# A change to a kernel

A Trainium2 kernel in Tile. Each change is traced through the code before it is run; then its result is given, and at the end why.

## The inputs

From the reference program:

~~~python
kernel_name = 'mk_adaln_attn_ffn_d1_seqx_r4_ac83b5'
~~~

The reference program's inputs, by name, type and shape:

~~~text
x: float32 [2, 1024, 256]
cond_8: float32 [2, 8]
L0_cond_W_base: float32 [256, 256]
L0_cond_b_base: float32 [256]
L0_cond_As: float32 [8, 16, 256]
L0_cond_Bs: float32 [8, 256, 16]
L0_attn_in_proj_w: float32 [1024, 256]
L0_attn_out_proj_w: float32 [256, 512]
L0_attn_conv_w_f: float32 [512, 4]
L0_attn_conv_b_f: float32 [512]
L0_attn_x_proj_w_f: float32 [48, 512]
L0_attn_dt_proj_w_f: float32 [512, 16]
L0_attn_dt_proj_b_f: float32 [512]
L0_attn_A_log_f: float32 [512, 16]
L0_attn_D_f: float32 [512]
L0_attn_conv_w_r: float32 [512, 4]
L0_attn_conv_b_r: float32 [512]
L0_attn_x_proj_w_r: float32 [48, 512]
L0_attn_dt_proj_w_r: float32 [512, 16]
L0_attn_dt_proj_b_r: float32 [512]
L0_attn_A_log_r: float32 [512, 16]
L0_attn_D_r: float32 [512]
L0_cond2_weight: float32 [8, 256, 256]
L0_cond2_mask: float32 [256, 256]
L0_cond2_bias: float32 [256]
L0_ffn_Wg: float32 [256, 8]
L0_ffn_bg: float32 [8]
L0_ffn_W1: float32 [8, 256, 1024]
L0_ffn_W2: float32 [8, 1024, 256]
L0_ffn_W3: float32 [8, 256, 1024]
~~~

## The kernel

This version passes the check below. Parts that the changes do not touch are left out, as marked.

~~~python
from contextlib import ExitStack
from functools import partial
import concourse.bass as bass
import concourse.tile as tile
from concourse import mybir
from concourse.bass import ds, ts
from concourse.masks import make_identity, make_upper_triangular
from concourse._compat import with_exitstack
F32 = mybir.dt.float32
BF16 = mybir.dt.bfloat16
I32 = mybir.dt.int32
AF = mybir.ActivationFunctionType
ALU = mybir.AluOpType
AX = mybir.AxisListType
PSUM = bass.MemoryType.PSUM
P = 128
B, L, DM = 2, 1024, 256
NT = B * L
DI, NS, DTR, DC = 512, 16, 16, 4
NE, HF = 8, 1024
TC = 512
KD = DM // P
KI = DI // P
KH = HF // P
NCH = L // TC
PADX = DC - 1
QW = 32
NI = P // QW
NG = NS // NI
NQ = DI // QW
LORA_SCALE = 2.0
NTC = NT // TC
NTT = NT // P
NBLK = 2 * NTT + NE - 1
FIRST = 8
WBUFS = 3
ROW_B, ROW_C, ROW_DT, XROWS = 0, 32, 64, 80
# ... lines 38 to 61 left out
):
    nc = tc.nc
    const = ctx.enter_context(tc.tile_pool(name="const", bufs=1))
    ident = const.tile([P, P], F32, name="ident")
    make_identity(nc, ident)
    xT = const.tile([P, KD, NT], F32, name="xT")
    xT_src = xT_in.rearrange("(k p) t -> p k t", p=P)
    wbotT = const.tile([P, B, KD, DM], F32, name="wbotT")
    c2_bias_sb = const.tile([P, KD], F32, name="c2_bias_sb")
    moe_dram = ctx.enter_context(tc.tile_pool(name="moe_dram", bufs=1, space=bass.MemoryType.DRAM))
    yrows = moe_dram.tile([NT + P, DM], F32, name="yrows")
    xrows = moe_dram.tile([NT + P, DM], F32, name="xrows")
    xrows0 = moe_dram.tile([L, DM], F32, name="xrows0")
    in_eff = const.tile([P, B, KD, 2 * DI], F32, name="in_eff")
    xp = const.tile([P, KI, L + 2 * PADX], F32, name="xp")
    wg_sb = const.tile([P, KD, NE], F32, name="wg_sb")
    bg_sb = const.tile([P, NE], F32, name="bg_sb")
    logits = const.tile([P, NTT, NE], F32, name="logits")
    consumed = const.tile([P, NE], F32, name="consumed")
    eid = const.tile([P, WBUFS + NBLK], F32, name="eid")
    ctl = const.tile([P, 2, NBLK], I32, name="ctl")
    pair = ctx.enter_context(tc.tile_pool(name="pair", bufs=2))
    small = ctx.enter_context(tc.tile_pool(name="small", bufs=2))
    mamba = ExitStack()
    dram = mamba.enter_context(tc.tile_pool(name="dram", bufs=2, space=bass.MemoryType.DRAM))
    mconst = mamba.enter_context(tc.tile_pool(name="mconst", bufs=1))
    in_bias = mconst.tile([P, 2 * KI], F32, name="in_bias")
    dirs = []
    for tag, (conv_w, conv_b, xprojT, dtprojT, dt_b, a_log, d_skip) in (("f", dir_f), ("r", dir_r)):
        dirs.append(
            dict(
                conv_w=mconst.tile([P, KI, DC], F32, name=f"conv_w_{tag}"),
                conv_b=mconst.tile([P, KI], F32, name=f"conv_b_{tag}"),
                xprojT=mconst.tile([P, KI, XROWS], F32, name=f"xprojT_{tag}"),
                dtprojT=mconst.tile([XROWS, DI], F32, name=f"dtprojT_{tag}"),
                dt_b=mconst.tile([P, KI], F32, name=f"dt_b_{tag}"),
                a=mconst.tile([P, NQ, NG], F32, name=f"a_{tag}"),
                d=mconst.tile([P, KI], F32, name=f"d_{tag}"),
                ddiag=mconst.tile([P, KI, P], F32, name=f"ddiag_{tag}"),
# ... lines 101 to 115 left out
    def ready_dir(rev):
        w = dirs[rev]
        nc.scalar.activation(w["a"], w["a"], AF.Exp)
        nc.gpsimd.tensor_scalar(w["a"], w["a"], -1.0, None, ALU.mult)
        for d in range(KI):
            nc.gpsimd.tensor_scalar(w["ddiag"][:, d, :], ident, w["d"][:, d : d + 1], None, ALU.mult)
    cdiag = mconst.tile([P, KI, DC, P], F32, name="cdiag")
    def conv_diagonals(rev, d):
        for k in range(DC):
            nc.gpsimd.tensor_scalar(
                cdiag[:, d, k, :], ident, dirs[rev]["conv_w"][:, d, k : k + 1], None, ALU.mult
            )
    with (
        tc.tile_pool(name="fold_sb", bufs=1) as fsb,
        tc.tile_pool(name="c2", bufs=1) as c2,
        tc.tile_pool(name="fold_ps", bufs=2, space=PSUM) as fps,
    ):
        w_baseT_sb = fsb.tile([P, KD, DM], F32, name="w_baseT_sb")
        asT_sb = fsb.tile([P, KD, P], F32, name="asT_sb")
        bsT_sb = fsb.tile([P, DM], F32, name="bsT_sb")
        crow_sb = fsb.tile([P, B], F32, name="crow_sb")
        b_base_sb = fsb.tile([P, KD], F32, name="b_base_sb")
        in_projT_sb = fsb.tile([P, KD, 2 * DI], F32, name="in_projT_sb")
# ... lines 139 to 152 left out
        as_ps = fps.tile([P, DM], F32, tag="w", name="as_ps")
        for k in range(KD):
            nc.tensor.transpose(as_ps[:, ts(k, P)], asT_sb[:, k, :], ident)
        as_sb = fsb.tile([P, DM], F32, name="as_sb")
        nc.vector.tensor_copy(as_sb, as_ps)
        bsT_w = fsb.tile([P, B, DM], F32, name="bsT_w")
        w_eff = fsb.tile([P, B, KD, DM], F32, name="w_eff")
        def effective(b):
# ... lines 161 to 163 left out
            for m in range(KD):
                pw = fps.tile([P, DM], F32, tag="w", name=f"pw_{b}_{m}")
# ... lines 166 to 174 left out
        def effective_in(b, n):
            for k in range(KD):
                pe = fps.tile([P, DI], F32, tag="e", name=f"pe_{b}_{k}_{n}")
                for m in range(KD):
                    nc.tensor.matmul(
                        pe,
                        w_eff[:, b, m, ts(k, P)],
                        in_projT_sb[:, m, ts(n, DI)],
                        start=(m == 0),
                        stop=(m == KD - 1),
                    )
                nc.vector.tensor_copy(in_eff[:, b, k, ts(n, DI)], pe)
        def bias_in(n):
            pib = fps.tile([P, KI], F32, tag="w", name=f"pib_{n}")
            for m in range(KI):
                for k in range(KD):
                    nc.tensor.matmul(
                        pib[:, m : m + 1],
                        in_projT_sb[:, k, ds(n * DI + m * P, P)],
                        b_base_sb[:, k : k + 1],
                        start=(k == 0),
                        stop=(k == KD - 1),
                    )
            nc.vector.tensor_copy(in_bias[:, ts(n, KI)], pib)
# ... lines 199 to 207 left out
        c2_w_sb = c2.tile([P, NE, KD, DM], F32, name="c2_w_sb")
        c2_m_sb = c2.tile([P, KD, DM], F32, name="c2_m_sb")
        y_sb = c2.tile([P, B * NE], F32, name="y_sb")
# ... lines 211 to 228 left out
    out_projT_sb = mconst.tile([P, KI, DM], F32, name="out_projT_sb")
# ... lines 230 to 240 left out
    fold = mconst.tile([P, QW], F32, name="fold")
# ... lines 242 to 245 left out
    hpool = mamba.enter_context(tc.tile_pool(name="hpool", bufs=4, **own))
    ring = mamba.enter_context(tc.tile_pool(name="ring", bufs=3, **own))
    ps_b = mamba.enter_context(tc.tile_pool(name="ps_b", bufs=1, space=PSUM, **own))
    ps_a = mamba.enter_context(tc.tile_pool(name="ps_a", bufs=2, space=PSUM, **own))
    ps_y = mamba.enter_context(tc.tile_pool(name="ps_y", bufs=1, space=PSUM, **own))
    ps_m = mamba.enter_context(tc.tile_pool(name="ps_m", bufs=1, space=PSUM, **own))
# ... lines 252 to 258 left out
    def bank(name):
        turn_no[0] += 1
        if starting and turn_no[0] % 3:
            return ps_a.tile([P, TC], F32, tag="da", name=name)
        return ps_m.tile([P, TC], F32, tag="mm", name=name)
    nc.gpsimd.memset(xp[:, :, 0:PADX], 0.0)
    nc.gpsimd.memset(xp[:, :, PADX + L : L + 2 * PADX], 0.0)
    def project(ps, b, m, cols):
        for k in range(KD):
            nc.tensor.matmul(
                ps, in_eff[:, b, k, ts(m, P)], xT[:, k, cols], start=(k == 0), stop=(k == KD - 1)
            )
    def step(product, act=(), hold=1, vector=(), pool=(), then=()):
        return dict(
            product=product,
            act=list(act),
            hold=hold,
            vector=list(vector),
            pool=list(pool),
            then=list(then),
        )
    def step_in(b, c, m):
        box = {}
        def product():
            box["ps"] = bank(f"px_{b}_{c}_{m}")
            project(box["ps"], b, m, ds(b * L + c * TC, TC))
        def evict():
            nc.scalar.activation(
                xp[:, m, ds(PADX + c * TC, TC)],
                box["ps"],
                AF.Identity,
                bias=in_bias[:, m : m + 1],
            )
        return step(product, [evict])
    szs = {}
    def step_gate(i, m):
        b, rev, c = order[i]
        box = {}
        def product():
            if m == 0:
                szs[i] = pair.tile([P, KI, TC], F32, tag="sz", name=f"sz_{i}")
            box["ps"] = bank(f"pz_{i}_{m}")
            project(box["ps"], b, KI + m, ds(b * L + c * TC, TC))
        def evict():
            nc.scalar.activation(
                szs[i][:, m, :], box["ps"], AF.Identity, bias=in_bias[:, KI + m : KI + m + 1]
            )
        return step(product, [evict])
    blocks = {}
    def steps_prepare(i):
        b, rev, c = order[i]
        w = dirs[rev]
        nm = f"{b}_{rev}_{c}"
        blk = blocks[i] = {}
        blk["xc"] = xc = pair.tile([P, KI, TC], F32, tag="xc", name=f"xc_{nm}")
        out = []
        def conv(d):
            box = {}
            def product():
                box["ps"] = bank(f"pcv_{nm}_{d}")
                for k in range(DC):
                    off = c * TC + (2 * PADX - k if rev else k)
                    nc.tensor.matmul(
                        box["ps"],
                        cdiag[:, d, k, :],
                        xp[:, d, ds(off, TC)],
                        start=(k == 0),
                        stop=(k == DC - 1),
                    )
            def evict():
                done = nc.scalar.activation(
                    xc[:, d, :],
                    box["ps"],
                    AF.Silu if starting else AF.Identity,
                    bias=w["conv_b"][:, d : d + 1],
                )
                if starting and d == KI - 1:
                    exp_and_log_after(done)
            return step(product, [evict])
        def exp_and_log_after(done):
            with tc.issue_after(done.ins):
                nc.scalar.preload_act_table_set("natural_log_exp_and_others")
        def silu(v, tag):
            box = {}
            def act1():
                box["e"] = small.tile([P, TC], F32, tag=tag, name=f"silu_{tag}_{nm}")
                nc.scalar.activation(box["e"], v, AF.Exp, scale=-1.0)
            def act2():
                nc.scalar.activation(box["e"], box["e"], AF.Ln, bias=1.0)
            def act3():
                nc.scalar.activation(box["e"], box["e"], AF.Exp, scale=-1.0)
            def multiply():
                nc.gpsimd.tensor_tensor(v, v, box["e"], ALU.mult)
                blk["silus"] = blk.get("silus", 0) + 1
            return [act1, act2, act3], multiply
        def also(st, acts, multiply):
            st.setdefault("also", []).append(step(None, acts, pool=[multiply]))
        def x_proj():
            box = {}
            def product():
                assert starting or blk["silus"] >= (KI + 2 if rev else KI)
                box["ps"] = bank(f"pd_{nm}")
                for k in range(KI):
                    nc.tensor.matmul(
                        box["ps"][0:XROWS, :],
                        w["xprojT"][:, k, :],
                        xc[:, k, :],
                        start=(k == 0),
                        stop=(k == KI - 1),
                    )
            def evict():
                blk["xdbl"] = small.tile([XROWS, TC], F32, tag="xdbl", name=f"xdbl_{nm}")
                nc.scalar.copy(blk["xdbl"], box["ps"][0:XROWS, :])
            def write_c():
                blk["crow"] = dram.tile([NI, NG * TC], F32, tag="crow", name=f"crow_{nm}")
                nc.sync.dma_start(
                    blk["crow"].rearrange("i (s t) -> (i s) t", s=NG),
                    blk["xdbl"][ROW_C : ROW_C + NS, :],
                )
            def read_c(s):
                if s == 0:
                    blk["c4"] = pair.tile([P, NG, TC], F32, tag="c4", name=f"c4_{nm}")
                nc.sync.dma_start(
                    blk["c4"][:, s, :],
                    blk["crow"][:, ts(s, TC)].unsqueeze(1).to_broadcast([NI, QW, TC]),
                )
            reads = [partial(read_c, s) for s in range(NG)]
            return step(product, [evict], then=[write_c, None, *reads])
        def delta(d):
            box = {}
            def product():
                box["ps"] = bank(f"pt_{nm}_{d}")
                nc.tensor.matmul(
                    box["ps"],
                    w["dtprojT"][ROW_DT : ROW_DT + DTR, ts(d, P)],
                    blk["xdbl"][ROW_DT : ROW_DT + DTR, :],
                    start=True,
                    stop=True,
                )
                if d == 0:
                    blk["rows"] = dram.tile([2, DI, TC], F32, tag="rows", name=f"rows_{nm}")
            def tile_(tag):
                box[tag] = small.tile([P, TC], F32, tag=tag, name=f"{tag}_{nm}_{d}")
                return box[tag]
            bias = w["dt_b"][:, d : d + 1]
            adder = nc.vector if starting and d < 2 else nc.gpsimd
            def evict1():
                nc.scalar.activation(tile_("dt"), box["ps"], AF.Relu, bias=bias)
            def evict2():
                nc.scalar.activation(tile_("ev"), box["ps"], AF.Abs, bias=bias)
            def act1():
                nc.scalar.activation(box["ev"], box["ev"], AF.Exp, scale=-1.0)
            def act2():
                nc.scalar.activation(tile_("u"), box["ev"], AF.Identity, bias=1.0)
            def act3():
                nc.scalar.activation(tile_("av"), box["u"], AF.Ln)
            def act4():
                nc.scalar.activation(box["u"], box["u"], AF.Identity, bias=-1.0)
            def add1():
                adder.tensor_tensor(box["ev"], box["ev"], box["u"], ALU.subtract)
            def add2():
                adder.tensor_tensor(box["av"], box["av"], box["ev"], ALU.add)
            def add3():
                adder.tensor_tensor(box["dt"], box["dt"], box["av"], ALU.add)
            def add4():
                adder.tensor_tensor(box["u"], box["dt"], xc[:, d, :], ALU.mult)
            def write1():
                nc.sync.dma_start(blk["rows"][0, ts(d, P), :], box["dt"])
            def write2():
                blk["wrote"] = nc.sync.dma_start(blk["rows"][1, ts(d, P), :], box["u"])
                blk["written"] = d + 1
# ... lines 430 to 437 left out
        if not starting:
            tags = ("ev", "u", "av", "dt")
            for d, tag in enumerate(tags):
                acts, multiply = silu(xc[:, d, :], tag)
                out[d]["act"] += acts
                out[d]["pool"].append(multiply)
                if rev and d in (1, 2):
                    also(out[d], *silu(szs[i][:, d - 1, :], tags[d - 1]))
            out[-1]["hold"] = len(out[-1]["act"])
        if i + 1 < nblk and order[i + 1][1] != rev:
            out[-1]["pool"] += [partial(conv_diagonals, 1 - rev, d) for d in range(KI)]
        out.append(x_proj())
        if rev:
            for d in (2, 3):
# ... lines 452 to 457 left out
        def product():
            assert (i, KI - 1) in taken
            box["ps"] = bank(f"po_{i}_{m}")
            for k in range(KI):
                nc.tensor.matmul(
                    box["ps"],
                    out_projT_sb[:, k, ts(m, P)],
                    ysums[c][:, k, :],
                    start=(k == 0),
                    stop=(k == KI - 1),
                )
        def evict():
            x_m = xT[:, m, ds(b * L + c * TC, TC)]
            nc.vector.tensor_tensor(x_m, x_m, box["ps"], ALU.add)
        return step(product, hold=0, vector=[evict])
    taken = set()
    states, ysums, hbs, spreads, das, quads = {}, {}, {}, {}, {}, {}
    def broadcast_b(i):
        b4 = blocks[i]["b4"] = ps_b.tile([P, NG, TC], F32, tag="b4", name=f"b4_{i}")
        for s in range(NG):
            nc.tensor.matmul(
                b4[:, s, :],
                sel[:, s].rearrange("n i c -> n (i c)"),
                blocks[i]["xdbl"][ROW_B : ROW_B + NS, :],
                start=True,
                stop=True,
            )
    def spread(j):
        i, g = divmod(j, NQ)
        rows = blocks[i]["rows"]
        assert blocks[i].get("written", 0) > g // NI, (i, g)
        out = []
        for w, tag in enumerate(("dt4", "dtx4")):
            t = ring.tile([P, TC], F32, tag=tag, name=f"{tag}_{j}")
            nc.sync.dma_start(
                t, rows[w, ts(g, QW), :].unsqueeze(0).to_broadcast([NI, QW, TC])
            )
            out.append(t)
        spreads[j] = out
    def decay(j, s):
        if j >= total:
            return
        i, g = divmod(j, NQ)
        da = das[j, s] = ps_a.tile([P, TC], F32, tag="da", name=f"da_{j}_{s}")
        a = dirs[order[i][1]]["a"]
        nc.scalar.activation(da, spreads[j][0], AF.Exp, scale=a[:, g, s : s + 1])
    def inject(j):
        i, g = divmod(j, NQ)
        b, rev, c = order[i]
        if i % NCH == 0 and g == 0:
            states[b, rev] = small.tile([P, NQ, NG], F32, tag="state", name=f"state_{i}")
        hb = hbs[j] = hpool.tile([P, NG, TC], F32, tag="hb", name=f"hb_{j}")
        nc.vector.tensor_tensor(
            hb,
            spreads[j][1].unsqueeze(1).to_broadcast([P, NG, TC]),
            blocks[i]["b4"],
            ALU.mult,
        )
    def scan(j, s):
        i, g = divmod(j, NQ)
        b, rev, c = order[i]
        turned = -1 if rev else 1
        h_s = hbs[j][:, s, ::turned]
        nc.vector.tensor_tensor_scan(
            h_s,
            das.pop((j, s))[:, ::turned],
            h_s,
            0.0 if i % NCH == 0 else states[b, rev][:, g, s : s + 1],
            ALU.mult,
            ALU.add,
        )
    def readout(j):
        i, g = divmod(j, NQ)
        b, rev, c = order[i]
        hb = hbs[j]
        if i % NCH != NCH - 1:
            nc.gpsimd.tensor_copy(states[b, rev][:, g, :], hb[:, :, 0 if rev else TC - 1])
        if j + 1 < total:
            nc.gpsimd.tensor_tensor(hb, hb, blocks[i]["c4"], ALU.mult)
            return
        for s in range(NG):
            eng = nc.vector if s == NG - 1 else nc.gpsimd
            eng.tensor_tensor(hb[:, s, :], hb[:, s, :], blocks[i]["c4"][:, s, :], ALU.mult)
    def add_states(group):
        i, g = divmod(group[0], NQ)
        b, rev, c = order[i]
        d = g // NI
        w, xc = dirs[rev], blocks[i]["xc"]
        if g % NI == 0:
            yp = quads[i] = ps_y.tile([P, TC], F32, tag="yp", name=f"yp_{i}_{d}")
            nc.tensor.matmul(
                yp, w["ddiag"][:, d, :], xc[:, d, :], start=True, stop=False, skip_group_check=True
            )
            if rev:
                nc.tensor.matmul(
                    yp, ident, ysums[c][:, d, :], start=False, stop=False, skip_group_check=True
                )
        yp = quads[i]
        for s in range(NG):
            for j in group:
                q = j % NI
                nc.tensor.matmul(
                    yp[ts(q, QW), :],
                    fold,
                    hbs[j][:, s, :],
                    start=False,
                    stop=(s == NG - 1),
                    tile_position=(0, q * QW),
                    skip_group_check=True,
# ... lines 567 to 569 left out
    def take(i, d):
        b, rev, c = order[i]
        if not rev and d == 0:
            ysums[c] = pair.tile([P, KI, TC], F32, tag="ysum", name=f"ysum_{i}")
        yp, ysum = quads[i], ysums[c]
        taken.add((i, d))
        if rev:
            nc.vector.tensor_tensor(ysum[:, d, :], szs[i][:, d, :], yp, ALU.mult)
        else:
            nc.scalar.copy(ysum[:, d, :], yp)
    outs, b_left = {}, []
    def last_out(m, ks):
        if m not in outs:
            if m == 0:
                outs[m] = ps_m.tile([P, TC], F32, tag="mm", name="po_last_0")
            else:
                b_left.append(ps_b.tile([P, NG, TC], F32, tag="b4", name="b_left"))
                outs[m] = b_left[0][:, NG - 1, :]
        for k in ks:
            nc.tensor.matmul(
                outs[m],
                out_projT_sb[:, k, ts(m, P)],
                ysums[order[-1][2]][:, k, :],
                start=(k == 0),
                stop=(k == KI - 1),
            )
    XT = in_eff[:, 0, :, 0:TC]
    xr = in_eff[:, 0, :, TC : 2 * TC].rearrange("p h (q m) -> p h q m", m=DM)
    NQC = TC // P
    NT0 = L // P
    def rows_product(px, t, m):
        for k in range(KD):
            nc.tensor.matmul(
                px,
                wbotT[:, t * TC // L, k, ts(m, P)],
                xT[:, k, ts(t, TC)],
                start=(k == 0),
                stop=(k == KD - 1),
            )
    def rows_evict(px, m):
        nc.scalar.activation(XT[:, m, :], px, AF.Identity, bias=c2_bias_sb[:, m : m + 1])
    def rows_sum(t, m):
        acc = xT[:, m, ts(t, TC)]
        nc.gpsimd.tensor_tensor(acc, acc, XT[:, m, :], ALU.add)
    def logits_product(plog):
        for q in range(NQC):
            for k in range(KD):
                nc.tensor.matmul(
                    plog[:, q, :],
                    XT[:, k, ts(q, P)],
                    wg_sb[:, k, :],
                    start=(k == 0),
                    stop=(k == KD - 1),
                )
    def logits_evict(plog, t):
        nc.vector.tensor_tensor(
            logits[:, ts(t, NQC), :], plog, bg_sb.unsqueeze(1).to_broadcast([P, NQC, NE]), ALU.add
        )
    def turn_rows(pt, h):
        for q in range(2):
            for k in range(KD):
                nc.tensor.transpose(pt[:, q, ts(k, P)], XT[:, k, ts(2 * h + q, P)], ident)
    def turn_evict(pt, h):
        nc.scalar.copy(xr[:, h], pt)
    def write_rows(t, h, eng):
        for dest in (xrows, xrows0)[: 2 if t < NCH else 1]:
            eng.dma_start(
                dest[ds(t * TC + h * 2 * P, 2 * P), :].rearrange("(q p) m -> p q m", p=P), xr[:, h]
            )
    def steps_rows(t):
        def banked(shape, product, evict, nm):
            box = {}
            def start():
                n = 1
                for k in shape[1:]:
                    n *= k
                ps = bank(nm)[:, 0:n]
                if len(shape) == 3:
                    ps = ps.rearrange("p (a b) -> p a b", a=shape[1])
                box["ps"] = ps
                product(ps)
            return start, lambda: evict(box["ps"])
        out = []
        for m in range(KD):
            start, evict = banked(
                [P, TC], partial(rows_product, t=t, m=m), partial(rows_evict, m=m), f"pX_{t}_{m}"
            )
            sums = [partial(rows_sum, t, k) for k in range(KD)] if m == KD - 1 else []
            out.append(step(start, [evict], pool=sums))
        start, evict = banked([P, NQC, NE], logits_product, partial(logits_evict, t=t), f"plog_{t}")
        out.append(step(start, hold=0, vector=[evict]))
        for h in range(2):
            start, evict = banked(
                [P, 2, DM], partial(turn_rows, h=h), partial(turn_evict, h=h), f"pxr_{t}_{h}"
            )
            out.append(step(start, [evict], then=[partial(write_rows, t, h, nc.sync)]))
        return out
    col = const.tile([P, P], F32, name="col")
    col128 = const.tile([P, NBLK], F32, name="col128")
    rank = const.tile([P, NE], F32, name="rank")
    place = const.tile([P, 3], F32, name="place")
    tilenum = const.tile([P, NTT], F32, name="tilenum")
    ones = const.tile([P, P], BF16, name="ones")
    earlier = const.tile([P, P], BF16, name="earlier")
    def routing_constants():
        def iota(t, pattern, base=0, per_partition=0):
            nc.gpsimd.iota(
                t,
                pattern=pattern,
                base=base,
                channel_multiplier=per_partition,
                allow_small_or_imprecise_dtypes=True,
            )
# ... lines 683 to 688 left out
        nc.gpsimd.memset(place[:, 2:3], 0.0)
        make_upper_triangular(nc, earlier, val=1.0, diag=False)
        nc.gpsimd.memset(ones, 1.0)
        nc.gpsimd.tensor_tensor(earlier, earlier, ones, ALU.subtract)
        nc.gpsimd.memset(eid[:, 0:WBUFS], -1.0)
    gates_of, index_of = {}, {}
    def routing(ph, f32, bf16, hoff):
# ... lines 696 to 698 left out
        V = nc.vector
        E = nc.gpsimd if ph == 0 else V
        G = [P, nt, NE]
        def tiles(flat_, **sizes):
            names = " ".join(sizes)
            return flat_.rearrange(f"p ({names}) -> p {names}", **sizes)
# ... lines 705 to 712 left out
        nc.gpsimd.memset(seg[:, :, 0:1], 0.0)
        rank_b = rank.unsqueeze(1).to_broadcast(G)
        def argmax(i, logit):
            top, hot = tops[:, i], hots[:, i]
            return [
                lambda: V.tensor_reduce(top, logit, AX.X, ALU.max),
                lambda: V.tensor_tensor(
                    hot, logit, top.unsqueeze(2).to_broadcast(G), ALU.is_equal
                ),
                lambda: V.tensor_tensor(hot, hot, rank_b, ALU.mult),
                lambda: V.tensor_reduce(win, hot, AX.X, ALU.max),
                lambda: V.tensor_tensor(hot, rank_b, win.unsqueeze(2).to_broadcast(G), ALU.is_equal),
            ]
        mine = logits[:, 0:nt, :]
# ... lines 727 to 746 left out
        def number(i):
            return lambda: E.tensor_copy(vals[:, 0, ts(i, nt)], tilenum[:, 0:nt])
# ... lines 749 to 774 left out
        def rank_product(ps):
            box["rank"] = ps[:, 0 : npairs + NE]
            pr = ps[:, 0:npairs]
            nc.tensor.matmul(
                pr, ones, cum.rearrange("p e t -> p (e t)"), start=True, stop=False
            )
            nc.tensor.matmul(
                pr, earlier, picked.rearrange("p e t -> p (e t)"), start=False, stop=True
            )
            nc.tensor.matmul(
                ps[:, npairs : npairs + NE], ones, cum[:, :, nt - 1], start=True, stop=True
            )
        r["rank"] = rank_product
        r["rank_out"] = [lambda: nc.scalar.copy(ranked, box["rank"])]
        K = nt
# ... lines 790 to 792 left out
        FB = [P, NE, K]
# ... lines 794 to 814 left out
        ET = [P, NE, nt]
# ... lines 816 to 844 left out
        OK = [P, n2, nb + 1]
# ... lines 846 to 863 left out
        after = tiles(f32(nb * NE), k=nb, e=NE)
        AB = [P, nb, NE]
# ... lines 866 to 881 left out
        PARTS = 4
        HV = [P, n2 // PARTS, 5, nb]
        def values(part):
            return lambda: E.tensor_tensor(
                hv[:, part],
                hot[:, part].unsqueeze(2).to_broadcast(HV),
                vals[:, :, part].rearrange("p c n -> p n c").unsqueeze(3).to_broadcast(HV),
                ALU.mult,
            )
        r["values"] = [values(ts(k, n2 // PARTS)) for k in range(PARTS)]
        def places_hot(i):
# ... lines 893 to 904 left out
            HO = [P, nt, P]
            return [
                lambda: E.tensor_tensor(
                    hoff[i],
                    col.unsqueeze(1).to_broadcast(HO),
                    off[:, ts(i, nt)].unsqueeze(2).to_broadcast(HO),
                    ALU.is_equal,
                )
# ... lines 913 to 916 left out
        def slots_product(ps):
            box["slots"] = ps[:, 0 : 5 * nb]
            for n in range(n2):
                nc.tensor.matmul(
                    box["slots"],
                    hoff[n // nt][:, n % nt, :],
                    hv[:, n].rearrange("p c k -> p (c k)"),
                    start=(n == 0),
                    stop=(n == n2 - 1),
                )
        r["slots"] = slots_product
        r["slots_out"] = [lambda: nc.scalar.copy(slots, box["slots"])]
        gate = gates_of[ph] = const.tile([P, nb], F32, name=f"gate_{ph}")
        index = index_of[ph] = const.tile([P, nb], I32, name=f"index_{ph}")
# ... lines 931 to 946 left out
    def slot_of(j):
        ph = int(j >= FIRST)
        return ph, j - ph * FIRST
    def gather(j, xg):
        ph, k = slot_of(j)
        nc.gpsimd.indirect_dma_start(
            out=xg,
            out_offset=None,
            in_=xrows if ph else xrows0,
            in_offset=bass.IndirectOffsetOnAxis(ap=index_of[ph][:, k : k + 1], axis=0),
        )
# ... lines 958 to 967 left out
    def load_first(part):
        if not first_expert:
            first_expert.append(nc.sync.value_load(ctl[0:1, 0, 0:1], min_val=0, max_val=NE - 1))
        e = ds(first_expert[0], 1)
        w1_sb, w3_sb, w2_sb = wbufs[0]
# ... lines 973 to 982 left out
    def load_weights(j):
        if j < WBUFS:
            wbufs.append(
                (
                    pair.tile([P, KD, HF], F32, tag="sz", name=f"w1_{j}"),
                    pair.tile([P, KD, HF], F32, tag="xc", name=f"w3_{j}"),
                    pair.tile([P, KH, DM], F32, tag="c4", name=f"w2_{j}"),
# ... lines 990 to 999 left out
    with tc.high_priority():
        last = []
        for st in [step_in(0, 0, m) for m in range(KI)] + steps_prepare(0):
            st["product"]()
            for f in st["act"] + st["pool"]:
                f()
            if st["pool"]:
                for f in st["then"]:
                    f()
            else:
                last += [f for f in st["then"] if f]
            if blocks[0].get("written") == 2 and last:
                with tc.issue_after(blocks[0]["wrote"].ins):
                    for f in last:
                        f()
                last = []
    starting = False
    ready_dir(1)
    def background(i):
        b, rev, c = order[i]
        new = [k for k in range(1, nblk) if order[k][0] != order[k - 1][0]]
        first = [step_in(0, 1, m) for m in range(KI)] if i == 0 else []
        out = [step_out(i - 1, m) for m in range(KD)] if i and order[i - 1][1] else []
        between = []
        if i + 1 in new:
            between += [step_in(b + 1, 1, m) for m in range(KI)]
        if i + 2 in new:
            between += [step_in(b + 1, 0, m) for m in range(KI)]
        if i + 2 < nblk and order[i + 2][1]:
            between += [step_gate(i + 2, m) for m in range(KI)]
        if i + 1 == nblk:
            return t00[2:] + out + [rank_step] + t11 + [None, slot_step]
        *conv, x_proj, d0, d1, d2, d3 = steps_prepare(i + 1)
        assert len(conv) == KI
        deltas = [d0, d1, d2, d3]
        tail = []
        if i + 3 == nblk:
            tail = t01[:2]
        elif i + 2 == nblk:
            between, tail = t01[2:] + t00[:1], t00[1:2]
        rest = [None, x_proj]
        for st in deltas:
            rest += [st, between.pop(0) if between else None]
        return first + conv[:2] + out + conv[2:] + rest + between + tail
    t01, t00, t11 = (steps_rows(t) for t in (1, 0, NCH + 1))
    extra = {}
    def beside(i, g, **what):
        at = extra.setdefault(i * NQ + g, dict(sp=[], act=[], vector=[], pool=[]))
        for k, fs in what.items():
            at[k] += fs
    beside(5, 0, pool=[routing_constants])
    r0 = {}
    def route_first():
        slots = [
            small.tile([P, TC], F32, tag=tag, name=f"route_{tag}") for tag in ("dt", "ev", "u")
        ]
        free = [0] * len(slots)
        def f32(n):
            k = next(k for k in range(len(slots)) if free[k] + n <= TC)
            free[k] += n
            return slots[k][:, free[k] - n : free[k]]
        half = small.tile([P, 2 * TC], BF16, tag="av", name="route_av")
        used = [0]
        def bf16(n):
            used[0] += n
            assert used[0] <= 2 * TC
            return half[:, used[0] - n : used[0]]
        hoff = [
            small.tile([P, NT0, P], BF16, tag=tag, name=f"hoff_0_{tag}") for tag in ("dt", "ev")
        ]
        r0.update(routing(0, f32, bf16, hoff))
        r0["xg"] = small.tile([P, 2, DM], F32, tag="u", name="xg_first")
        halves = small.tile([P, 2, DM], F32, tag="av", name="zeros")
# ... lines 1073 to 1075 left out
    def zero(t0, n):
        nc.sync.dma_start(
            yrows[ds(t0 * P, n * P), :].rearrange("(t p) m -> p t m", p=P),
            r0["zeros"].unsqueeze(1).to_broadcast([P, n, DM]),
        )
    def zero_spare():
        nc.sync.dma_start(xrows[NT : NT + P, :], r0["zeros"])
        zero(NTT, 1)
    def run(*keys):
        def f():
            for k in keys:
                for g in r0[k]:
                    g()
        return [f]
    def run_rank():
        return r0["rank"](bank("prank"))
    def run_slots():
        return r0["slots"](bank("pslot"))
# ... lines 1094 to 1096 left out
    for k in range(4):
        beside(last_block, 1 + k, sp=[partial(zero, k * NTT // 4, NTT // 4)])
    beside(last_block, 5, sp=[zero_spare])
    beside(last_block, 0, act=[route_first])
    beside(last_block, 1, vector=run("first"))
    beside(last_block, 2, vector=run("second"))
    beside(last_block, 3, vector=run("picked", "cum"))
    beside(last_block, 4, act=run("exp"))
    beside(last_block, 5, pool=run("denominator"))
    beside(last_block, 6, vector=run("inverse", "counts", "ends"))
    beside(last_block, 7, vector=run("places"), pool=run("gates"))
    beside(last_block, 8, vector=run("blocks"))
    beside(last_block, 9, vector=run("experts"), pool=run("hot_0"))
    beside(last_block, 10, pool=run("hot_1", "values"))
    beside(last_block, 13, pool=run("index") + [lambda: gather(0, r0["xg"][:, 0, :])])
    beside(last_block, 14, pool=[lambda: gather(1, r0["xg"][:, 1, :])])
    for k in range(4):
        beside(last_block, 11 + k, sp=[partial(load_first, k)])
    beside(last_block, 14, sp=[lambda: load_weights(1)])
    traced = nc.cur_bb.bb.instructions
    pinned = {}
    def pin(start):
        no_sync = mybir.DependencyInfo(
            mybir.DependencyClass.NoSync, mybir.DependencyReason.DATA
        )
        for ins in traced[start:]:
            if ins.engine in pinned:
                tc.add_manual_dep(ins, pinned[ins.engine], no_sync, reason="in order")
            pinned[ins.engine] = ins.name
    AHEAD = 2
    ACT_CAP, POOL_CAP = 6, 2
    steps, held = [], 0
    act_q, pool_q, vec_q, takes, sp_q = [], [], [], {}, {}
    def begin(st):
        nonlocal held
        st["product"]()
        held = st["hold"] + len(st["vector"])
        for one in [st, *st.get("also", ())]:
            for k, f in enumerate(one["act"]):
                frees = one is st and k < st["hold"]
                act_q.append((f, frees, one if k == len(one["act"]) - 1 else None))
        vec_q.extend(st["vector"])
    def after_act(j, st):
        if st["pool"]:
            pool_q.extend((f, st if k == len(st["pool"]) - 1 else None) for k, f in enumerate(st["pool"]))
        else:
            after_pool(j, st)
    def after_pool(j, st):
        for k, f in enumerate(st["then"]):
            if f:
                sp_q.setdefault(j + (1 if st["pool"] else 1 + k), []).append(f)
    mark = len(traced)
    broadcast_b(0)
    for j in range(AHEAD):
        spread(j)
    decay(0, 0)
    decay(0, 1)
    pin(mark)
    for j in range(total):
        mark = len(traced)
        i, g = divmod(j, NQ)
        if g == 0:
            steps += background(i)
        for f in sp_q.pop(j, ()):
            f()
        if j + AHEAD < total:
            spread(j + AHEAD)
        more = extra.pop(j, dict(sp=[], act=[], vector=[], pool=[]))
        for f in more["sp"]:
            f()
        inject(j)
        acts = []
        if ("act", j) in takes:
            acts.append((takes.pop(("act", j)), False, None))
        while act_q and len(acts) < ACT_CAP:
            acts.append(act_q.pop(0))
        for f, frees, st in acts:
            f()
            held -= frees
            if st:
                after_act(j, st)
        for f in more["act"]:
            f()
        if g == NQ - 1 and i + 1 < nblk:
            broadcast_b(i + 1)
        if steps and not held:
            st = steps.pop(0)
            if st:
                begin(st)
        if j and g % 2 == 0:
            add_states((j - 2, j - 1))
            i0, g0 = divmod(j - 2, NQ)
            if g0 % NI == NI - 2:
                rev0 = order[i0][1]
                takes["vec" if rev0 else "act", j + 1 if rev0 else j + 2] = partial(
                    take, i0, g0 // NI
                )
        if j + KD >= total:
            last_out(j + KD - total, range(KI - 1))
        for s in range(NG):
            scan(j, s)
            decay(j + (s + 2) // NG, (s + 2) % NG)
            if s == 1 and ("vec", j) in takes:
                takes.pop(("vec", j))()
            elif s == NG - 2:
                for f in more["vector"]:
                    f()
            elif s == NG - 1 and vec_q:
                vec_q.pop(0)()
                held -= 1
        for f, st in [pool_q.pop(0) for _ in range(min(POOL_CAP, len(pool_q)))]:
            f()
            if st:
# ... lines 1210 to 1213 left out
        pin(mark)
    assert not (steps or act_q or pool_q or vec_q or sp_q or extra or takes)
    NH = HF // TC
    def hidden(j, n, xs, pa, pb, h):
        w1_sb, w3_sb, _ = wbufs[j % WBUFS]
        for w_sb, ps in ((w1_sb, pa), (w3_sb, pb)):
            for k in range(KD):
                nc.tensor.matmul(
                    ps, xs[:, k, :], w_sb[:, k, ts(n, TC)], start=(k == 0), stop=(k == KD - 1)
                )
        nc.scalar.activation(h, pa, AF.Silu)
        nc.vector.tensor_tensor(h, h, pb, ALU.mult)
    mark = len(traced)
    last_t = NTC - NCH
    add_states((total - 2, total - 1))
    xg = r0["xg"][:, 0, :]
    nc.vector.tensor_scalar(xg, xg, gates_of[0][:, 0:1], None, ALU.mult)
    pt = b_left[0][:, 0, 0:DM].rearrange("p (k t) -> p k t", k=KD)
    for k in range(KD):
# ... lines 1233 to 1235 left out
    h_first = small.tile([P, TC], F32, tag="dt", name="h_0_0")
# ... lines 1237 to 1244 left out
    work = ctx.enter_context(tc.tile_pool(name="work", bufs=2, **own))
    gath = ctx.enter_context(tc.tile_pool(name="gath", bufs=6, **own))
    moe = ctx.enter_context(tc.tile_pool(name="moe", bufs=1, **own))
    ps_ab = ctx.enter_context(tc.tile_pool(name="ps_ab", bufs=2, space=PSUM, **own))
    ps_t = ctx.enter_context(tc.tile_pool(name="ps_t", bufs=2, space=PSUM, **own))
    ps_o = ctx.enter_context(tc.tile_pool(name="ps_o", bufs=2, space=PSUM, **own))
    def scale(j):
        ph, k = slot_of(j)
        xg = coming[j]
        nc.vector.tensor_scalar(xg, xg, gates_of[ph][:, k : k + 1], None, ALU.mult)
    def turn(j):
        xg = coming.pop(j)
        pt = ps_t.tile([P, KD, P], F32, tag="t", name=f"pxs_{j}")
        for k in range(KD):
            nc.tensor.transpose(pt[:, k, :], xg[:, ts(k, P)], ident)
        xs = work.tile([P, KD, P], F32, tag="xs", name=f"xs_{j}")
        nc.vector.tensor_copy(xs, pt)
        return xs
    def first_layer(j, n, xs):
        pa = ps_ab.tile([P, TC], F32, tag="pa", name=f"pA_{j}_{n}")
        pb = ps_ab.tile([P, TC], F32, tag="pb", name=f"pB_{j}_{n}")
        h = work.tile([P, TC], F32, tag=f"h{n}", name=f"h_{j}_{n}")
        hidden(j, n, xs, pa, pb, h)
        return h
    def turn_hidden(j, h):
        hT = work.tile([P, KH, P], F32, tag="hT", name=f"hT_{j}")
        per = TC // P
        for n in range(NH):
            pt = ps_t.tile([P, per, P], F32, tag="t", name=f"phT_{j}_{n}")
            for k in range(per):
                nc.tensor.transpose(pt[:, k, :], h[n][:, ts(k, P)], ident)
            copy = nc.scalar.copy if n % 2 == 0 else nc.vector.tensor_copy
            copy(hT[:, ts(n, per), :], pt)
        return hT
    def second_layer(j, hT):
        w2_sb = wbufs[j % WBUFS][2]
        po = ps_o.tile([P, DM], F32, tag="po", name=f"pO_{j}")
        for k in range(KH):
            nc.tensor.matmul(po, hT[:, k, :], w2_sb[:, k, :], start=(k == 0), stop=(k == KH - 1))
        y = work.tile([P, DM], F32, tag="y", name=f"y_{j}")
        nc.scalar.copy(y, po)
        ph, k = slot_of(j)
        nc.gpsimd.indirect_dma_start(
            out=yrows,
            out_offset=bass.IndirectOffsetOnAxis(ap=index_of[ph][:, k : k + 1], axis=0),
            in_=y,
            in_offset=None,
            compute_op=ALU.add,
        )
    GATHERS = 3
    coming = {1: r0["xg"][:, 1, :]}
    def fetch(j):
        coming[j] = gath.tile([P, DM], F32, tag="xg", name=f"xg_{j}")
        gather(j, coming[j])
    made = []
    def made_of(dtype, n):
        made.append(moe.tile([P, n], dtype, name=f"route_{len(made)}"))
        return made[-1]
    hoff = [moe.tile([P, NTT, P], BF16, name=f"hoff_1_{i}") for i in range(2)]
    r1 = routing(1, partial(made_of, F32), partial(made_of, BF16), hoff)
    def rank_1():
        r1["rank"](ps_o.tile([P, NE * NTT + NE], F32, tag="po", name="prank_1"))
    def slots_1():
        r1["slots"](ps_o.tile([P, 5 * (NBLK - FIRST)], F32, tag="po", name="pslot_1"))
    slices = [
# ... lines 1310 to 1313 left out
        r1["rank_out"] + r1["counts"] + r1["ends"] + r1["places"],
        r1["blocks"][:3],
        r1["blocks"][3:],
        r1["values"][:2],
        r1["values"][2:],
# ... lines 1319 to 1322 left out
    ]
    assert 3 * (FIRST - GATHERS - 1) + 1 == len(slices)
    def route(j):
        if j and slices:
            for f in slices.pop(0):
                f()
    mark = len(traced)
    for j in range(2, GATHERS):
        fetch(j)
    xs, before = r0["xs"], None
    for j in range(NBLK):
        if j + 1 < NBLK:
            scale(j + 1)
        h = [first_layer(j, 0, xs) if j else h_first]
        route(j)
        hT = turn_hidden(j - 1, before) if j else None
        for n in range(1, NH):
            h.append(first_layer(j, n, xs))
        if not j:
            for m in range(KD):
                px = ps_t.tile([P, TC], F32, tag="t", name=f"pX_{last_t}_{m}")
# ... lines 1344 to 1351 left out
        if not j:
            plog = ps_o.tile([P, NQC, NE], F32, tag="po", name=f"plog_{last_t}")
            logits_product(plog)
            logits_evict(plog, last_t)
            for k in range(2):
                pt = ps_t.tile([P, 2, DM], F32, tag="t", name=f"pxr_{last_t}_{k}")
# ... lines 1358 to 1367 left out
        before = h
    second_layer(NBLK - 1, turn_hidden(NBLK - 1, before))
    pin(mark)
    yrs = [pair.tile([P, L // P, DM], F32, tag="ysum", name=f"yr_{b}") for b in range(B)]
# ... lines 1372 to 1374 left out
    for t in range(NTC):
        yr = yrs[t // NCH][:, ts(t % NCH, NQC), :]
        for m in range(KD):
            pt = ps_ab.tile([P, TC], F32, tag="pa" if m == 0 else "pb", name=f"pyT_{t}_{m}")
# ... lines 1379 to 1383 left out
def kernel(**inputs):
# ... lines 1385 to 1388 left out
    def rows(v):
        return np.reshape(v, (-1, P)).T
# ... lines 1391 to 1424 left out
    for name, v in laid.items():
        v = np.ascontiguousarray(v)
        arrays[f"in_{name}_dram"] = v
        ap[name] = nc.dram_tensor(
            f"in_{name}_dram", v.shape, mybir.dt.from_np(v.dtype), kind="ExternalInput"
        ).ap()
    out = nc.dram_tensor("out_0_dram", (DM, NT), F32, kind="ExternalOutput").ap()
# ... lines 1432 to 1446 left out
~~~

## The check

Each version is built for the chip and then run in the instruction-level simulator with its race detector on. The run must end, and the outputs must be finite and agree with the reference within bounds. A version can fail by a data race, a semaphore race, a deadlock, NaN or inf, wrong values, a read of memory that it has not written, or a refusal by the build. The simulator fills memory that was never written with NaN and refuses most reads of bytes that still belong to an earlier tile. Tile gives a tile its slot at its first write; tiles of one tag take their slots in the order in which the code first writes them, while other ready work may be reordered; a deadlock over slots is found when the kernel is built.

## Change 1, to the kernel above

~~~diff
--- before.py
+++ after.py
@@ -507,12 +507,17 @@
         if i % NCH == 0 and g == 0:
             states[b, rev] = small.tile([P, NQ, NG], F32, tag="state", name=f"state_{i}")
         hb = hbs[j] = hpool.tile([P, NG, TC], F32, tag="hb", name=f"hb_{j}")
-        nc.vector.tensor_tensor(
-            hb,
-            spreads[j][1].unsqueeze(1).to_broadcast([P, NG, TC]),
-            blocks[i]["b4"],
-            ALU.mult,
-        )
+        parts = [slice(s, s + 1) for s in range(NG)] if g == 0 else [slice(0, NG)]
+        return [
+            partial(
+                nc.vector.tensor_tensor,
+                hb[:, s, :],
+                spreads[j][1].unsqueeze(1).to_broadcast([P, s.stop - s.start, TC]),
+                blocks[i]["b4"][:, s, :],
+                ALU.mult,
+            )
+            for s in parts
+        ]
     def scan(j, s):
         i, g = divmod(j, NQ)
         b, rev, c = order[i]
@@ -1124,7 +1129,7 @@
                 tc.add_manual_dep(ins, pinned[ins.engine], no_sync, reason="in order")
             pinned[ins.engine] = ins.name
     AHEAD = 2
-    ACT_CAP, POOL_CAP = 6, 2
+    ACT_CAP, POOL_CAP = 4, 2
     steps, held = [], 0
     act_q, pool_q, vec_q, takes, sp_q = [], [], [], {}, {}
     def begin(st):
@@ -1145,6 +1150,13 @@
         for k, f in enumerate(st["then"]):
             if f:
                 sp_q.setdefault(j + (1 if st["pool"] else 1 + k), []).append(f)
+    def next_act(j):
+        nonlocal held
+        f, frees, st = act_q.pop(0)
+        f()
+        held -= frees
+        if st:
+            after_act(j, st)
     mark = len(traced)
     broadcast_b(0)
     for j in range(AHEAD):
@@ -1164,17 +1176,13 @@
         more = extra.pop(j, dict(sp=[], act=[], vector=[], pool=[]))
         for f in more["sp"]:
             f()
-        inject(j)
-        acts = []
+        injects = inject(j)
+        injects.pop(0)()
         if ("act", j) in takes:
-            acts.append((takes.pop(("act", j)), False, None))
-        while act_q and len(acts) < ACT_CAP:
-            acts.append(act_q.pop(0))
-        for f, frees, st in acts:
-            f()
-            held -= frees
-            if st:
-                after_act(j, st)
+            act_q.insert(0, (takes.pop(("act", j)), False, None))
+        for _ in range(min(4 if i!=6 else 6, len(act_q))):
+            next_act(j)
+        late = min(2, len(act_q)) if i!=6 else 0
         for f in more["act"]:
             f()
         if g == NQ - 1 and i + 1 < nblk:
@@ -1195,6 +1203,11 @@
             last_out(j + KD - total, range(KI - 1))
         for s in range(NG):
             scan(j, s)
+            if injects:
+                injects.pop(0)()
+            if s >= NG - 2 and late:
+                next_act(j)
+                late -= 1
             decay(j + (s + 2) // NG, (s + 2) % NG)
             if s == 1 and ("vec", j) in takes:
                 takes.pop(("vec", j))()
~~~

### Trace

1. Hunks in order.
 - `inject`: returns a list of partials. At `g == 0` there are four, one per `s`; otherwise one. Touches `hb` (pool hpool, 4 slots), `spreads[j][1]` (ring, 3 slots) and `b4` (4 PSUM banks).
 - `ACT_CAP` becomes 4. The new loop writes its numbers out, so the printed lines no longer use the name.
 - `next_act` is new: pops one entry of `act_q`, runs it, updates `held`, calls `after_act`.
 - Main loop: first inject part, a due take put at the front of `act_q`, 4 early acts (6 when `i == 6`), then `late` up to 2.
 - Scan loop: remaining inject parts after each scan, late acts at `s` = 2 and 3, ahead of `decay`.

2. Shapes of the split. NI = 128/32 = 4, NG = 16/4 = 4, NQ = 16. `hb[:, s, :]` with a one-element slice is [P,1,512], `b4[:, s, :]` is the same, and the broadcast is [P,1,512]. One input is SBUF and one is PSUM, so the Trainium skill's limit of one PSUM tensor input per VectorE instruction holds. With `slice(0, 4)` the operands are the old ones.

3. Is each slice of `hb` written before its scan? At j=0: part 0 runs before the loop; scan 0, part 1; scan 1, part 2; scan 2, part 3; scan 3, list empty. Every scan s follows part s. At j=1 the list empties at the first pop. `readout` and `add_states` read `hbs[j]` after all four are traced: the printed `add_states((j - 2, j - 1))` names only earlier groups. No unwritten slice is read.

4. Can `b4` be replaced under a delayed part? `broadcast_b(i + 1)` is traced at `g == NQ - 1`, where inject has one part, already issued. Delayed parts occur at g=0 and finish in that iteration. `b_left` also takes tag b4, at j=127 (g=15), after the sole part. Tile sees every reader, so the single slot is released after the last one.

5. Ring slots: `spread(j + 2)` takes the slot of j-1. The delayed parts read `spreads[j]`, whose slot is wanted again by `spread(j + 3)` in iteration j+1. All its readers are traced by then.

6. `held` and `next_act`. `nonlocal held` matches `begin`. The take tuple has `frees` False and `st` None. `late` is counted before `begin`, which only appends, so `pop(0)` never meets an empty list, and FIFO order puts late acts from older steps first. The late loop has exactly two places, s=2 and s=3. Per iteration the total stays 6, the take included, as before. What changes: acts 5 and 6 free `held` after the `if steps and not held` test, so a step may begin one iteration later. Does any deadline break?

7. Deadlines. With no stall the entries per block (assuming the order f0, f1, r1, r0 for each b, partly left out) are 18, 14, 14, 16, 16, 16, 15, 13, for 16 iterations each. Block 7's fixed slots are tight: `run("first")` at j=113 needs the logits of t=0, so `t00[2]` must begin by 112.

8. Block 0: steps have 4 or 6 acts, with `hold` 1 on the first three convs and 4 on the last conv. The takes at g=6, 10, 14 push at most one act to late. The last conv begins at 7 and its 4 acts go at 8, with no take there. No new stall; 18 entries end at j=17.

9. Block 1 prepares a reversed block: convs have 4, 7, 7, 4 acts. c0 at 18, c1 at 19, c2 at 20, c3 at 21. At 22 the queue is the take, 2 of c2 and 4 of c3: 6 are run and one hold remains, so nothing begins, in both versions. None begins at 23, x_proj at 24. The two gate silus for d=2, 3 are attached in left-out lines. If they hang on x_proj (7 acts), d0 begins at 25, its holds clear in the early four at 26 (take, one leftover, two evictions), d1 at 27, d2 at 29, d3 at 31, last gate at 32. This equals the old timing. If they hang on the deltas, a stall appears at 31.

10. Block 2: c0 at 33 to c3 at 36. At 37 the queue is 2 of c2 and 4 of c3; the old code cleared all six, the new one leaves two for late. A real new stall: None moves from 37 to 38, x_proj at 39, d0 at 40. The block has 14 entries for the 15 iterations from 33 to 47, so its last step begins at 47 and block 3 starts at 48. `spread(48)` at 46 needs d0's rows: d0 acts end at 42, adds by about 44, write at 45 or sooner. The `c4` reads follow the eviction at 40 at offsets 3 to 6, ending at 46, before readout 48.

11. Blocks 3 and 4 have plain convs of 4 acts, each clearing in the early four; 16 entries fit with no stall. Takes at g=6 and 10 move one trailing act only. In block 4 c3 starts at 69 and its four go at 70, where a take sits (g=6): old total 5 of 6 cleared the hold; new early is the take plus 3, so one hold stays.

12. That corrects step 11: block 4 begins c0 64, c1 65, out 66, 67, c2 68, c3 69, and stalls once at 70. None 71, x_proj 72, d0 73, ending at 80. Block 5 then starts at 81: c1 82, c2 83, c3 84. At 85 the queue is 6 with no take (takes at 82, 86): c2's remainder 1 or 2 plus four. Counting: at 83 c1's 7 acts lose 6; at 84 the 8 lose 6; at 85, 2 of c2 and 4 of c3, early four leave two holds. None begins at 86, x_proj 87, d0 88. The old one had None at 85. So block 5 is one late if block 4 ends one late.

13. Follow it: d0 88, gate 89, d1 90, gate 91, d2 92, gate 93, d3 94, gate 95, `t01[0]` 96, `t01[1]` 97, c0 of block 6 at 98, against 97 before. Block 6 then runs at six: None 102, x_proj 103, d0 104, the tail at 112. `t00[2]` would begin at 113, and its `logits_evict` runs from `vec_q` at `s == NG - 1`, after `more["vector"]` at `s == NG - 2`. `run("first")` would read logits of t=0 before the write.

14. Check of the step at 70: is a take due there? In block 4, `add_states` with g0=2 occurs at j=68 and `takes["act", 70]` is set, so yes: g=6. c3's `hold` is `len(out[-1]["act"])` = 4. `min(4, len)` with the take leaves c3's fourth act for late, so `held` is 1 at the test. The old code took five of six. The stall follows from printed lines, provided that block 4 starts at 64 with two outs between c1 and c2, as `first + conv[:2] + out + conv[2:]` says.

15. Is there slack? Block 4 has 16 entries (4 convs, 2 outs, None, x_proj, 8), block 5 has 16, block 6 has 15 but started at 97 before, ending exactly at 111. None is left to absorb the stall. By the same delay rank moves from 117 to 118, so `rank_out` lands at 119 after `counts` at 118, and the slot step moves from 124 to 125, its copy to 126, after `index` at 125. The final assert still holds: the queues drain by 127.

16. Ranking: the split of `inject` is sound. The first fault is the read of `logits[:, 0:4, :]`, never written at that point; stale routing data follow. The order list and the delta lines are unseen, which leaves doubt, but any variant only adds delay. The forecast is a read of memory not yet written.

Verdict before the run: it reads memory that it has not written, or goes out of bounds (chance of passing: 35 in 100).

### Result

The version read memory that it had not written, or went out of bounds.

~~~text
RuntimeError: Attempt to read data for sbuf tensor logits_75 (id: 14) accessed memory that's partially uninitialized
~~~

## Trying a fix

Step 13 found this: `logits_75` is the `logits` tile, partially uninitialized because `t00[2]` slips past 112 and `run("first")` at 113 precedes its `logits_evict`. The four-act limit set this off. Any freeing entry among the six must run before the `held` test, as formerly.

~~~diff
--- before.py
+++ after.py
@@ -1181,7 +1181,10 @@
         if ("act", j) in takes:
             act_q.insert(0, (takes.pop(("act", j)), False, None))
-        for _ in range(min(4 if i!=6 else 6, len(act_q))):
+        burst = act_q[: ACT_CAP + 2]
+        freeing = [k + 1 for k, entry in enumerate(burst) if entry[1]]
+        early = len(burst) if i == 6 else max([min(ACT_CAP, len(burst)), *freeing])
+        late = len(burst) - early
+        for _ in range(early):
             next_act(j)
-        late = min(2, len(act_q)) if i!=6 else 0
         for f in more["act"]:
             f()
~~~

Every `held` decrement from `act_q` again precedes the step test, and each iteration still runs at most six entries, take included. Steps therefore begin at their former iterations, so `t00[2]` meets 112 and the later rank and slot steps keep their places. Only non-freeing acts stay late, at most two, which fits the two late positions. The remaining risk is a slot deadlock or another fault from moving those acts among the decays, or from the split `inject`, hidden until now; neither is apparent. Chance of passing: 88 in 100.

The patched version passed the check.

The run confirms the build and the simulated order, not a chip, where the patched version was not run. The patch cures the fault at its root and mends the later rank and slot steps by the same rule. "must run before the `held` test" asks more than the fault needs: the stall at 70 alone would be absorbed by 85. Given up: freeing acts no longer run late, as at 22, 37 and 70. The split `inject` was not tested alone.

## Why change 1 failed

The rule, from the code and the message: a consumer pinned to a trip needs its producer's step begun early enough, and a step begins only under `if steps and not held`. Before the change all six acts ran ahead of that test.

Old stalls count too: that kernel stalls at 84, because a take at 82 leaves seven queued acts, and its block 6 still starts at 97, with no trip to spare for `t00[2]`. The failing version loses one trip at 70 and another at 85 in place of that stall. A chip would be harmed too: in the traced vector order the argmax precedes the write, so it routes on unwritten SBUF (not run).

The trace in hindsight. Steps 12 and 13 decided it, with the right cause; their trips 70, 85, 98 and 113 recount correctly.

Step 8, "steps have 4 or 6 acts": `step_in`, gates and x_proj have one. Step 9, "one hold remains" in both: at the new version's test three remain, and the late two then leave one. Step 11, "Blocks 3 and 4 ... no stall": block 4 stalls at 70, as step 12 corrects, and block 3 is reversed, so its takes go to `vec`. Step 16, "stale routing data": the message says uninitialized.

Step 9's gate placement and step 16's "any variant only adds delay" rested on left-out lines or a guess. The recount itself takes three things that the left-out lines hold: the order of the blocks, a hold of two on each delta step, and the two gate silus on x_proj. Step 15's late rank and slot steps would follow the same slip (not run); by the count the patched version does not have them.

To carry over. When a change moves queue releases past the test that starts the next step, replay the trip count block by block, old stalls included, up to each consumer pinned to a fixed trip.
